# A change to a kernel

A Trainium2 kernel in raw Bass. Each change is traced through the code before it is run; then its result is given, and at the end why.

## The kernel

This version passes the check below. Parts that the changes do not touch are left out, as marked.

~~~python
from contextlib import ExitStack
import math
import concourse.bass as bass
from concourse import mybir
P = 128
D = 256
KT = D // P
TOK = 4096
TILE = 512
SUB = TILE // P
NT = TOK // TILE
E = 16
# ... lines 13 to 15 left out
EPG = E // GROUPS
NB = TOK // P
GT = (3, 3, 2)
NG = len(GT)
TILE0 = [sum(GT[0:g]) for g in range(NG)]
GB = [SUB * n for n in GT]
GMAX = max(GB)
NP = NB // 2
PAIR0 = [2 * t for t in TILE0]
RP = [(4 * n + E) // 4 * 2 for n in GB]
XG_OF = (0, 1, 0)
XQ = 4
YO = 4
GBUF = 4
REST_SCATTER = (2, 1, 1)
REST_GATHER = (0, 0, 0)
PIECES_W = [(0, SH), (SH, SH + 6), (SH + 6, SH + 11), (SH + 11, NU)]
FIRST_NORMALIZE = {("route", 5): 3, ("both", 6): 4, ("both", 8): 5, ("shared", 2): 6, ("shared", 3): 7}
SECOND_NORMALIZE = {("route", 1): 2, ("shared", 2): 3, ("both", 6): 4, ("both", 8): 5, ("route", 10): 6, ("shared", 4): 7}
HEAD = 7
DIRECT = 3
LATE = ((), (10, 11))
PER = 6
WORDS = [(2 * n + PER - 1) // PER for n in RP]
LOGITS = ((0, 0), (1, 0), (0, 2 * P))
ROUND = 8388608.0
SENTINEL = -3.0e38
TAKEN = -2.0e38
LN_EPS = 1e-5
DI = 1024
CT = DI // P
NST = 64
HALF = P // 2
# ... lines 49 to 56 stand in the diff
U32 = mybir.dt.uint32
I32 = mybir.dt.int32
ALU = mybir.AluOpType
ACT = mybir.ActivationFunctionType
AX = mybir.AxisListType
def pairs_of_tiles(eng, body):
    for par in range(2):
        body(par, par)
    with eng.Fori(1, NT // 2 - 1) as i:
        for par in range(2):
            body(i * 2 + par, par)
    for par in range(2):
        body(NT - 2 + par, par)
def more(t, ahead):
    return not isinstance(t, int) or t + ahead < NT
def combine_at(g, b):
    return (13 if g == 0 else 4) + 8 * b // 5
def ffn_events(fresh):
    for r in range(0, 6):
        yield "route", r
    for r in range(0, 2 if fresh else 4):
        yield "shared", r
    for r in range(6, 10):
        yield "both", r
    for r in range(10, 12):
        yield "route", r
    if fresh:
        for r in range(2, 4):
            yield "shared", r
    else:
        yield "shared", 4
    for r in range(12, 16):
        yield "route", r
# ... lines 90 to 101 left out
class Places:
    def __init__(self, nc, label, base):
        self.nc, self.label, self.end, self.of = nc, label, base, {}
    def put(self, name, shape, dt=F32, at=None):
# ... lines 106 to 109 left out
        self.of[name] = start
        return self.nc.alloc_sbuf_tensor_at(f"{self.label}_{name}", shape, dt, offset=start)
def ffn_stage(nc, whole, consts, label, base, banks, src, dst, scratch, w, shared_sems, nth, spots=None):
# ... lines 113 to 132 left out
    wgu = sb("wgu", [P, E, KT, 2 * P])
    wd = sb("wd", [P, E, D])
    xq = sb("xq", [P, XQ, SUB, D])
    yo = sb("yo", [P, YO, TILE])
    xn = sb("xn", [P, NB, D])
    xin = sb("xin", [P, NT, SUB, D])
    gbuf = sb("gbuf", [P, GBUF, 4, D])
    xT = sb("xT", [P, 2, TILE])
# ... lines 141 to 143 left out
    wgu_sh = sb("wgu_sh", [P, SH, KT, 2 * P])
    wd_sh = sb("wd_sh", [P, SH, D])
# ... lines 146 to 168 left out
    wr = sb("wr", [P, KT, E])
# ... lines 170 to 185 left out
    w_in = sems("w_in", len(PIECES_W))
# ... lines 187 to 226 left out
    at_event = {e: k for k, e in enumerate(EVENTS)}
    FINAL = [("shared", 14), ("shared", 15)] + [("shared", r) for r in late]
    ROUTES = [(k, n) for k, (kind, n) in enumerate(EVENTS) if kind in ("route", "both")]
# ... lines 230 to 240 left out
    def unit_table():
        j = yy = 0
        table = []
        for k, (kind, n) in enumerate(EVENTS):
# ... lines 245 to 257 left out
    def sync(sp, other):
        def load_weights(piece):
            a, b = PIECES_W[piece]
            to_gu, to_d = (wgu_sh, wd_sh) if piece == 0 else (wgu[:, a - SH:b - SH], wd[:, a - SH:b - SH])
            sp.dma_start(to_gu.rearrange("p n k c -> p n (k c)"), w["gate_up"][:, a:b, :]).then_inc(w_in[piece], 16)
            sp.dma_start(to_d[:], w["down"][:, a:b, :]).then_inc(w_in[piece], 16)
# ... lines 264 to 411 left out
    def scalar(act, other):
        A = nc.scalar
# ... lines 414 to 419 left out
        def take_xT(k):
            act.wait_ge(xT_in_psum, k + 1)
            A.copy(xT[:, k % 2], turned(k)).then_inc(xT_ready, 1)
        def squash(g):
# ... lines 424 to 426 left out
            bank, col = LOGITS[g]
            A.activation(score_of[g % 2][:, 0:GB[g] * E], hT_bank[bank][:, col:col + GB[g] * E],
# ... lines 429 to 436 left out
        def take_y(g, i, yy):
# ... lines 438 to 441 left out
            A.copy(yo[:, n % YO, :], y_ps[:, yy % 2]).then_inc(y_out, 1)
# ... lines 443 to 454 left out
        for k, (kind, n) in enumerate(EVENTS):
# ... lines 456 to 484 left out
    def vector(dve, other):
# ... lines 486 to 776 left out
        for k, (kind, n) in enumerate(EVENTS):
# ... lines 778 to 812 left out
    def tensor(pe, other):
        T = nc.tensor
        def turn_x(k):
            kind, n = EVENTS[k]
            if kind == "routed":
                load = quad_no(n[0], n[1] // 2)
                pe.wait_ge(q_in[load % XQ], 16 * (load // XQ + 1))
                of = [xq[:, load % XQ, 2 * (n[1] % 2) + s, :] for s in range(2)]
            else:
                pe.wait_ge(xn_ready, SUB * (n // 2 + 1))
                of = [xn[:, 2 * n + s, :] for s in range(2)]
# ... lines 824 to 828 left out
            for s in range(2):
                for d in range(KT):
                    c = (2 * d + s) * P
                    last = T.transpose(turned(k)[:, c:c + P], of[s][:, d * P:(d + 1) * P], ident[:])
# ... lines 833 to 836 left out
        def router(k, r):
# ... lines 838 to 841 left out
            bank, col = LOGITS[g]
            col += 2 * (r - PAIR0[g]) * E
            for s in range(2):
                for d in range(KT):
                    last = T.matmul(hT_bank[bank][:, col + s * E:col + (s + 1) * E], x_of(k, s, d), wr[:, d, :],
                                    start=(d == 0), stop=(d == KT - 1))
            last.then_inc(logits_in_psum, 1)
        def weight(of, e):
            if isinstance(e, int):
                return of[:, e, :]
            return of[:, bass.ds(e, 1), :].rearrange("p o c -> p (o c)")
        def gate_up(j, k, experts):
# ... lines 854 to 856 left out
            if UNITS[j][0] == "routed":
                for s in range(2):
                    for d in range(KT):
                        last = T.matmul(gu_ps[:, j % 2, s * 2 * P:(s + 1) * 2 * P], x_of(k, s, d),
                                        weight(wgu[:, :, d, :], experts[s]), start=(d == 0), stop=(d == KT - 1))
            else:
                for half in range(2):
                    for d in range(KT):
                        last = T.matmul(gu_ps[:, j % 2, half * 2 * P:(half + 1) * 2 * P],
                                        wgu_sh[:, experts[0], d, half * P:(half + 1) * P],
                                        xT[:, k % 2, 2 * d * P:2 * (d + 1) * P], start=(d == 0), stop=(d == KT - 1))
# ... lines 868 to 873 left out
        def down(j, yy, experts):
# ... lines 875 to 884 left out
            for s in range(2):
                for i in units:
                    last = T.matmul(y_ps[:, yy % 2, s * D:(s + 1) * D], hT[:, i % 4, s * P:(s + 1) * P],
# ... lines 888 to 907 left out
        for k, (kind, n) in enumerate(EVENTS):
# ... lines 909 to 917 left out
            if kind == "routed" and n == (0, 0):
                pe.wait_ge(score_ready, NG)
                next(other, None)
                for piece in range(1, len(PIECES_W)):
                    pe.wait_ge(w_in[piece], 32)
            for u in range(UNITS_OF[kind]):
                if j == 0:
                    pe.wait_ge(w_in[0], 32)
# ... lines 926 to 954 left out
def attn_stage(nc, whole, consts, label, first, banks, src, dst, scratch, w, used):
    ident = consts["ident"]
    places = Places(nc, label, first["places"].end)
    old = first["places"].of
# ... lines 959 to 962 left out
    xu_ps, zy_ps, mm_ps, y_ps = banks
    K = 1024
    win_hi = sb("win_hi", [P, KT, NCOL], F32R, "wgu")
    xs = sb("xs", [P, 2, CT, TILE], F32, "wgu", 18 * K)
    win_lo = sb("win_lo", [P, KT, NCOL], F32R, "wgu", 50 * K)
    wout = sb("wout", [P, CT, 2, D], F32R, "wgu", 68 * K)
    x_ln = sb("x_ln", [P, SUB, D], F32, "wgu", 84 * K)
    xn = sb("xn", [P, SUB, D], F32, "wgu", 88 * K)
    bo_hi = sb("bo_hi", [P, 2, SUB, P], F32R, "xn", 20 * K)
    bo_lo = sb("bo_lo", [P, 2, SUB, P], F32R, "xn", 24 * K)
    X_hi = sb("X_hi", [P, DI], F32R, "xn", 28 * K)
    xT_lo = sb("xT_lo", [P, 2, KT, TILE], F32R, "xin")
    g = sb("g", [P, 4, TILE], F32, "xin", 8 * K)
    bc = sb("bc", [P, 2, TILE], F32, "xin", 16 * K)
    S = sb("S", [P, DI], F32, "xin", 20 * K)
    S_split = sb("S_split", [P, DI], F32R, "xin", 24 * K)
    sz = sb("sz", [P, DI], F32, "xin", 28 * K)
    ynT_hi = sb("ynT_hi", [P, CT, P], F32R, "gbuf")
    ynT_lo = sb("ynT_lo", [P, CT, P], F32R, "gbuf", 4 * K)
    x_res = sb("x_res", [P, SUB, D], F32, "gbuf", 8 * K)
    m_hi = sb("m_hi", [P, 2, SUB, P], F32R, "xT")
    m_lo = sb("m_lo", [P, 2, SUB, P], F32R, "xT", 4 * K)
    yn = sb("yn", [P, DI], F32, "xT", 8 * K)
    X_lo = sb("X_lo", [P, DI], F32R, "xT", 12 * K)
    c_twice = sb("c_twice", [P, 2, TILE], F32R, "score0")
    c_rest = sb("c_rest", [P, 2, TILE], F32R, "score0", 4 * K)
    tap0 = sb("tap0", [P, TILE], F32, "score0", 8 * K)
    m_full = sb("m_full", [P, SUB, P], F32, "score0", 10 * K)
    rows_a = sb("rows_a", [P, CT * NST + 2 * NST], F32, "gbuf", 4 * K)
    xT_hi = sb("xT_hi", [P, 2, KT, TILE], F32R)
    raw = sb("raw", [P, 2, TAPS - 1 + TILE])
    taps = sb("taps", [P, CT, TAPS])
    vecs = sb("vecs", [P, 3, CT])
    bias_out = sb("bias_out", [P, D])
# ... lines 997 to 1009 left out
    ones = raw[:].rearrange("p a t -> p (a t)")[:, 4 * P:5 * P]
    carry = sb("carry", [P, CT, TAPS - 1])
    ybn = sb("ybn", [P, 2, 6])
    ymv = sb("ymv", [P, 2])
    yvar = sb("yvar", [P, 1])
    yrstd = sb("yrstd", [P, 1])
    yneg = sb("yneg", [P, 1])
    ynb = sb("ynb", [P, 1])
    ga = sb("ga", [P, PAIRS])
    rates_a, row_a = rows_a[:, 0:CT * NST], rows_a[:, CT * NST:CT * NST + NST]
    grow_a = rows_a[:, CT * NST + NST:]
    gx, gb, gc, gh = (S[:, i * P:(i + 1) * P] for i in range(4))
    gbc = S[:, 4 * P:6 * P].rearrange("p (k t) -> p k t", k=2)
    gs = S_split[:, 0:PAIRS].bitcast(F32)
    pick = sb("pick", [P, 2])
    names = """raw_blank row_exp ga_exp rate_ready w_in0 w_in1 small_in rate_in a_in ga_in w_out w_hi w_lo w_lo_v init_p init_v init_a x_in ln_read var_ready rstd_ready
        xn_ready xT_in_psum xT_hi_ready xT_lo_ready bc_in_psum bc_copied g_ready g_hi_ready g_lo_ready bo_in_psum
        bo_hi_ready bo_lo_ready m_in_psum m_masked m_hi_ready m_lo_ready xp_in_psum raw_ready tap0_ready conv_done
        xs_ready X_in_psum X_hi_ready X_lo_ready z_in_psum z_ready y_in_psum y_gated yvar_ready ynb_ready yn_ready
        yn_in_psum ynT_hi_ready ynT_lo_ready out_in_psum out_added u_in_psum S_ready S_hi_ready S_lo_ready
        res_in res_biased stored chain pchain flag_sum flag_ready bias_in_psum
        gx_out gbc_out gbc_in gx_in gh_ready pair_done gchain""".split()
    s = {n: sem(n) for n in names}
    def after(eng, name, count):
        if not isinstance(count, int) or count > 0:
            eng.wait_ge(s[name], count)
    def final(c):
        return isinstance(c, int) and c == SUB * NT - 1
    def settle(eng):
        eng.wait_ge(s["init_p"], INIT_P)
    src_v = src.rearrange("(s p) d -> p s d", p=P)
    dst_v = dst.rearrange("(s p) d -> p s d", p=P)
    HALF_COL = NCOL // 2
    PIECES = [(HALF_COL, NCOL), (0, HALF_COL)]
    SPLIT = [(0, 3 * P), (3 * P, HALF_COL)]
    stage = xs[:].rearrange("p a c t -> p (a c t)")
    win_raw = [stage[:, n * KT * HALF_COL:(n + 1) * KT * HALF_COL].rearrange("p (k c) -> p k c", k=KT) for n in range(2)]
    wout_raw = stage[:, KT * NCOL:KT * NCOL + CT * D].rearrange("p (c d) -> p c d", c=CT)
    xg = scratch["x_rows"]
    bcg = scratch["bc_rows"]
    INIT_P = 16
    def sync(sp, after_it):
        def load_x(t):
            if isinstance(t, int):
                if t:
                    sp.wait_ge(s["ln_read"], t)
                sp.dma_start(x_ln[:], src_v[:, t * SUB:(t + 1) * SUB, :]).then_inc(s["x_in"], 16)
            else:
                at = sp.snap(t * SUB)
                sp.wait_ge(s["ln_read"], t)
                sp.dma_start(x_ln[:], src_v[:, bass.ds(at, SUB), :]).then_inc(s["x_in"], 16)
        sp.dma_start(rate[0:HALF, :], w["A"][0, :].rearrange("(n o) -> n o", o=1)).then_inc(s["rate_in"], 16)
        sp.dma_start(rate[HALF:P, :], w["A"][0, :].rearrange("(n o) -> n o", o=1)).then_inc(s["rate_in"], 16)
        sp.dma_start(taps[:], w["conv_w"]).then_inc(s["small_in"], 16)
        for i, name in enumerate(("conv_b", "ln_w", "ln_b")):
            sp.dma_start(vecs[:, i, :], w[name]).then_inc(s["small_in"], 16)
        sp.dma_start(ga[:], w["A_pairs"]).then_inc(s["ga_in"], 16)
        sp.dma_start(rates_a.rearrange("p (j n) -> p j n", n=NST),
                     w["A"].rearrange("(j p) n -> p j n", p=P)).then_inc(s["a_in"], 16)
        sp.dma_start(row_a, w["A"][0, :].partition_broadcast(P)).then_inc(s["a_in"], 16)
        yield
        sp.wait_ge(first["stored"][0], 16)
        load_x(0)
        yield
        sp.dma_start(win_raw[0], w["in_proj"][:, :, PIECES[0][0]:PIECES[0][1]]).then_inc(s["w_in0"], 16)
        sp.dma_start(win_raw[1], w["in_proj"][:, :, PIECES[1][0]:PIECES[1][1]]).then_inc(s["w_in1"], 16)
        sp.dma_start(wout_raw, w["out_proj"]).then_inc(s["w_out"], 16)
        sp.wait_ge(first["stored"][1], 16)
        load_x(1)
        yield
        sp.wait_ge(s["flag_ready"], 1)
        general = sp.value_load(flag[0:1, 0:1], min_val=0, max_val=1)
        def tile_of(v, t):
            if isinstance(t, int):
                return v[:, t * SUB:(t + 1) * SUB, :]
            return v[:, bass.ds(sp.snap(t * SUB), SUB), :]
        def keep_bc(t, par):
            settle(sp)
            with sp.If(general == 1):
                sp.wait_ge(s["bc_copied"], 2 * (t + 1))
                sp.dma_start(bcg[par], bc[:]).then_inc(s["gbc_out"], 16)
# ... lines 1091 to 1096 left out
        def load_res(t):
            settle(sp)
            of = tile_of(src_v, t)
            after(sp, "stored", 16 * t)
            sp.dma_start(x_res[:], of).then_inc(s["res_in"], 16)
        def tile(t, par):
            if more(t, 2):
                load_x(t + 2)
            for q in range(SUB):
                if isinstance(t, int):
# ... lines 1107 to 1111 left out
                with sp.If(general == 1):
# ... lines 1113 to 1118 left out
                    with sp.Fori(0, PAIRS) as pair:
                        for c in range(2):
                            if c == 0:
                                sp.wait_ge(s["gx_out"], sent)
                            sp.dma_start(gx[c * HALF:(c + 1) * HALF, :],
                                         xg[bass.ds(pair * 2 + c, 1), :].broadcast_to([HALF, P])).then_inc(s["gx_in"], 16)
                        sp.wait_ge(s["pair_done"], 1)
                        sp.sem_clear(s["pair_done"])
                if q == 0:
                    if not (isinstance(t, int) and t == 0):
# ... lines 1129 to 1132 left out
            if isinstance(t, int) and t == 1:
# ... lines 1134 to 1136 left out
            if isinstance(t, int) and t == NT - 2:
# ... lines 1138 to 1147 left out
    def gpsimd(pool, after_it):
# ... lines 1149 to 1163 left out
        lo, hi = slice(0, HALF), slice(HALF, P)
        kw = dict(channel_multiplier=0, allow_small_or_imprecise_dtypes=True)
        make(G.iota(expo[lo, 0, 0:HALF], [[-1, HALF]], base=HALF // 2, **kw))
        make(G.memset(expo[lo, 0, HALF:P], 0.0))
        make(G.iota(expo[hi, 0, :], [[-1, P]], base=HALF + HALF // 2, **kw))
        make(G.iota(expo[lo, 1, 0:HALF], [[1, HALF]], base=-(HALF // 2), **kw))
        make(G.memset(expo[lo, 1, HALF:P], 0.0))
        make(G.memset(expo[hi, 1, 0:HALF], 0.0))
        make(G.iota(expo[hi, 1, HALF:P], [[1, HALF]], base=-(HALF // 2), **kw))
# ... lines 1173 to 1180 left out
        make(G.affine_select(out=pick[:, 0:1], in_=ones[:, 0:1], compare_op=ALU.is_ge, fill=0.0, base=HALF - 1,
                             pattern=[[0, 1]], channel_multiplier=-1))
        make(G.affine_select(out=pick[:, 1:2], in_=ones[:, 0:1], compare_op=ALU.is_ge, fill=0.0, base=-HALF,
# ... lines 1184 to 1187 left out
        def scale_bc(t, par, parts=range(4)):
            pool.wait_ge(s["bc_copied"], 2 * (t + 1))
            for i in parts:
                G.tensor_tensor(g[:, i, :].rearrange("p (q t) -> p q t", q=SUB),
                                bc[:, i % 2, :].rearrange("p (q t) -> p q t", q=SUB),
# ... lines 1193 to 1196 left out
        def first_tap(t, par, j):
            new_chain()
            settle(pool)
            pool.wait_ge(s["raw_ready"], CT * t + j + 1)
            after(pool, "tap0_ready", CT * t + j)
            before = raw[:, j % 2, 0:TAPS - 1]
            end = raw[:, j % 2, TILE:TILE + TAPS - 1]
# ... lines 1204 to 1209 left out
            link(G.tensor_scalar(tap0[:], raw[:, j % 2, 0:TILE], taps[:, j, 0:1], None, ALU.mult))
# ... lines 1211 to 1239 left out
        def rest_of_S(c):
            with pool.If(general == 0):
                pool.wait_ge(s["S_hi_ready"], c + 1)
                G.tensor_tensor(S_split[0:HALF], S[0:HALF], S_split[0:HALF].bitcast(F32), ALU.subtract).then_inc(s["S_lo_ready"], 1)
        def tile(t, par):
            nx = 1 - par
            for q in range(SUB):
                c = SUB * t + q
                if more(t, 1):
                    first_tap(t + 1, nx, 2 * q + 1)
# ... lines 1250 to 1253 left out
                if q == SUB - 1 and more(t, 1):
                    settle(pool)
                    rest_of_m(t + 1, nx)
# ... lines 1257 to 1268 left out
                if q == 0 and more(t, 1):
                    scale_bc(t + 1, nx)
                if q < SUB - 1 and more(t, 1):
                    first_tap(t + 1, nx, 2 * q + 2)
                if q == 0:
                    settle(pool)
                    pool.wait_ge(s["res_in"], 16 * (t + 1))
                    G.tensor_tensor(x_res[:], x_res[:], bias_out[:].unsqueeze(1).broadcast_to([P, SUB, D]),
                                    ALU.add).then_inc(s["res_biased"], 1)
                if q == SUB - 1 and more(t, 2):
                    first_tap(t + 2, par, 0)
                if q == 1 and more(t, 2):
                    rstd_of(t + 2)
            if isinstance(t, int) and t == NT - 2:
                next(after_it, None)
        pairs_of_tiles(pool, tile)
    def scalar(act, after_it):
        A = nc.scalar
        act.wait_ge(s["rate_in"], 32)
        A.activation(rate[:], rate[:], ACT.Exp).then_inc(s["init_a"], 1)
        yield
        act.wait_ge(s["a_in"], 32)
        A.activation(grow_a, row_a, ACT.Exp).then_inc(s["row_exp"], 1)
        act.wait_ge(s["ga_in"], 16)
        A.activation(ga[:], ga[:], ACT.Exp).then_inc(s["ga_exp"], 1)
        act.wait_ge(s["ga_exp"], 1)
        A.activation(ga[:], ga[:], ACT.Exp, scale=-1.0).then_inc(s["init_a"], 1)
        act.wait_ge(s["rate_ready"], 1)
        act.wait_ge(s["init_p"], INIT_P)
        A.activation(tab[:], expo, ACT.Exp, scale=rate[:, 0:1]).then_inc(s["init_a"], 1)
        act.wait_ge(s["init_a"], 3)
        A.mul(tab[0:HALF, 0:2, HALF:P], ones[0:HALF, 0:P].rearrange("p (i t) -> p i t", i=2), 0.0).then_inc(s["init_a"], 1)
        A.mul(tab[HALF:P, 1, 0:HALF], ones[HALF:P, 0:HALF], 0.0).then_inc(s["init_a"], 1)
        A.activation(chunk_decay[:], rate[:], ACT.Exp, scale=float(P)).then_inc(s["init_a"], 1)
        def round_w(n):
            a, b = PIECES[n]
            act.wait_ge(s[f"w_in{n}"], 16)
            A.copy(win_hi[:, :, a:b], win_raw[n]).then_inc(s["w_hi"], 1)
        def round_xT(t, par):
# ... lines 1308 to 1316 stand in the diff
        def round_bo(t, par):
            act.wait_ge(s["bo_in_psum"], t + 1)
            A.copy(bo_hi[:, par].rearrange("p q t -> p (q t)"), mm_ps[:, 0, :]).then_inc(s["bo_hi_ready"], 1)
        def round_m(t, par):
            act.wait_ge(s["m_masked"], t + 1)
            A.copy(m_hi[:, par], m_full[:]).then_inc(s["m_hi_ready"], 1)
        def copy_xp(t, par, j):
            act.wait_ge(s["xp_in_psum"], CT * t + j + 1)
            after(act, "conv_done", CT * t + j - 1)
            A.copy(raw[:, j % 2, TAPS - 1:], mm_ps[:, j % 2, :])
            if isinstance(t, int) and t == 0:
                A.copy(carry[:, j, :], mm_ps[:, j % 2, TILE - (TAPS - 1):])
            A.activation(xs[:, par, j, :], mm_ps[:, j % 2, :], ACT.Identity, bias=vecs[:, 0, j:j + 1],
                         scale=taps[:, j, TAPS - 1:TAPS]).then_inc(s["raw_ready"], 1)
        def silu_x(t, par, j):
            act.wait_ge(s["conv_done"], CT * t + j + 1)
            A.activation(xs[:, par, j, :], xs[:, par, j, :], ACT.Silu).then_inc(s["xs_ready"], 1)
        def round_ynT(c):
            act.wait_ge(s["yn_in_psum"], c + 1)
            after(act, "out_in_psum", c)
            A.copy(ynT_hi[:].rearrange("p c t -> p (c t)"), zy_ps[:].rearrange("p b t -> p (b t)")).then_inc(s["ynT_hi_ready"], 1)
        def round_X(c):
            act.wait_ge(s["X_in_psum"], c + 1)
            after(act, "y_in_psum", c)
            A.copy(X_hi[:], xu_ps[:].rearrange("p b t -> p (b t)")).then_inc(s["X_hi_ready"], 1)
        def normalize_y(c):
            act.wait_ge(s["ynb_ready"], c + 1)
            A.activation(yn[:], yn[:], ACT.Identity, bias=ynb[:, 0:1], scale=yrstd[:, 0:1]).then_inc(s["yn_ready"], 1)
        def silu_z(c):
            act.wait_ge(s["z_in_psum"], c + 1)
            after(act, "y_gated", c)
            A.activation(sz[:], zy_ps[:].rearrange("p b t -> p (b t)"), ACT.Silu).then_inc(s["z_ready"], 1)
        yield
# ... lines 1350 to 1362 left out
        for j in range(CT):
            ins = A.activation(wout[:, j, 0, :], wout_raw[:, j, :], ACT.Identity, scale=vecs[:, 1, j:j + 1])
# ... lines 1365 to 1373 left out
        A.copy(bias_out[:], y_ps[:, 0, 0:D]).then_inc(s["init_a"], 1)
# ... lines 1375 to 1392 left out
        def tile(t, par):
            nx = 1 - par
            for q in range(SUB):
                c = SUB * t + q
                late = q == 0 and more(t, 1)
                if not (isinstance(c, int) and c == 0) and not late:
# ... lines 1399 to 1401 left out
                if more(t, 1):
                    copy_xp(t + 1, nx, 2 * q + 1)
                if q == 3 and more(t, 2):
                    round_xT(t + 2, par)
                if not final(c):
                    with act.If(general == 0):
                        act.wait_ge(s["y_in_psum"], c + 1)
                        act.wait_ge(s["S_ready"], c + 1)
                        A.copy(S_split[:], S[:]).then_inc(s["S_hi_ready"], 1)
                if late and not (isinstance(c, int) and c == 0):
# ... lines 1412 to 1418 left out
                if more(t, 1):
                    silu_x(t + 1, nx, 2 * q)
                    if q == 0:
                        with act.If(general == 1):
                            settle(act)
                            act.wait_ge(s["gbc_out"], 16 * (t + 1))
                            copy_bc(t + 1, nx, 0)
                        with act.Else():
                            settle(act)
                            copy_bc(t + 1, nx, 0)
                        copy_bc(t + 1, nx, 1)
                    if q == 1:
                        round_g(t + 1, nx)
                    if q == 2:
                        round_bo(t + 1, nx)
                if q < SUB - 1:
                    if more(t, 1):
                        copy_xp(t + 1, nx, 2 * q + 2)
# ... lines 1437 to 1439 left out
                    if more(t, 1):
                        round_X(c + 1)
                        silu_z(c + 1)
                        silu_x(t + 1, nx, 2 * q + 1)
                        if q == 2:
                            round_m(t + 1, nx)
# ... lines 1446 to 1449 left out
                else:
                    if more(t, 1):
                        silu_x(t + 1, nx, 2 * q + 1)
# ... lines 1453 to 1460 left out
    def vector(dve, after_it):
# ... lines 1462 to 1486 left out
        def rest_of_xT(t, par):
            dve.wait_ge(s["xT_hi_ready"], t + 1)
            V.tensor_tensor(xT_lo[:, par], mm_ps[:], xT_hi[:, par].bitcast(F32), ALU.subtract).then_inc(s["xT_lo_ready"], 1)
# ... lines 1490 to 1492 left out
        def rest_of_bo(t, par):
            dve.wait_ge(s["bo_hi_ready"], t + 1)
            V.tensor_tensor(bo_lo[:, par].rearrange("p q t -> p (q t)"), mm_ps[:, 0, :],
                            bo_hi[:, par].rearrange("p q t -> p (q t)").bitcast(F32), ALU.subtract).then_inc(s["bo_lo_ready"], 1)
        def mask_m(t, par):
# ... lines 1498 to 1500 left out
            V.copy_predicated(m_full[:], causal[:].unsqueeze(1).broadcast_to([P, SUB, P]),
                              mm_ps[:, 1, :].rearrange("p (q t) -> p q t", q=SUB)).then_inc(s["m_masked"], 1)
        def convolve(t, par, j, since=1, to=TAPS - 1):
            new_chain()
            if isinstance(t, int) and t == 0:
                dve.wait_ge(s["raw_blank"], 3)
                dve.wait_ge(s["raw_ready"], CT * t + j + 1)
# ... lines 1508 to 1511 left out
            for k in range(since, to):
                ins = V.scalar_tensor_tensor(out=acc, in0=raw[:, j % 2, k:k + TILE], scalar=taps[:, j, k:k + 1], in1=acc,
# ... lines 1514 to 1522 left out
        def add_out(t, c, q):
            dve.wait_ge(s["out_in_psum"], c + 1)
            dve.wait_ge(s["res_biased"], t + 1)
            V.tensor_tensor(x_res[:, q, :], xu_ps[:, 0, 0:D], x_res[:, q, :], ALU.add).then_inc(s["out_added"], 1)
# ... lines 1527 to 1536 left out
        rates3 = rates_a.rearrange("p (j n) -> p j n", n=NST)
        link(V.tensor_tensor(rates3, rates3, row_a.unsqueeze(1).broadcast_to([P, CT, NST]), ALU.not_equal))
# ... lines 1539 to 1544 left out
        V.tensor_scalar(flag[:], mm_ps[:, 1, TILE - 1:TILE], 0.5, None, ALU.is_gt).then_inc(s["flag_ready"], 1)
# ... lines 1546 to 1580 left out
        for j in range(CT):
            ins = V.scalar_tensor_tensor(out=wout[:, j, 1, :], in0=wout_raw[:, j, :], scalar=vecs[:, 1, j:j + 1],
# ... lines 1583 to 1587 left out
        def statistics_y(c):
            new_chain()
            dve.wait_ge(s["y_gated"], c + 1)
            link(V.bn_stats(ybn[:, 0, :], yn[:, 0:TILE]))
            link(V.bn_stats(ybn[:, 1, :], yn[:, TILE:2 * TILE]))
# ... lines 1593 to 1595 left out
        def tile(t, par):
            nx = 1 - par
            for q in range(SUB):
                c = SUB * t + q
                start = isinstance(c, int) and c == 0
# ... lines 1601 to 1636 left out
                if more(t, 1):
                    convolve(t + 1, nx, 2 * q)
# ... lines 1639 to 1647 left out
                if q < SUB - 1:
                    if q == 2 and more(t, 1):
                        rest_of_bo(t + 1, nx)
                    statistics_y(c)
                    if q == 2 and more(t, 1):
                        mask_m(t + 1, nx)
                    if q == 1:
                        add_out(t, c - 1, q - 1)
                    if more(t, 1):
                        convolve(t + 1, nx, 2 * q + 1)
# ... lines 1658 to 1665 left out
                    if q == 1 and more(t, 1):
                        rest_of_g(t + 1, nx)
                    if q == 2 and more(t, 2):
                        normalize(t + 2)
                    rest_of_X(c + 1)
                    if q == 0 and not more(t, 1):
                        next(after_it, None)
                else:
                    if more(t, 2):
                        rest_of_xT(t + 2, par)
                    if more(t, 1):
                        convolve(t + 1, nx, 2 * q + 1)
                    add_out(t, c - 1, q - 1)
                    statistics_y(c)
                    if more(t, 1):
                        rest_of_X(c + 1)
            if isinstance(t, int) and t >= NT - 2:
                next(after_it, None)
        pairs_of_tiles(dve, tile)
        rest_of_ynT(SUB * NT - 1)
        next(after_it, None)
        add_out(NT - 1, SUB * NT - 1, SUB - 1)
    def tensor(pe, after_it):
        def product(out, w_hi, w_lo, x_hi, x_lo, start, stop):
            nc.tensor.matmul(out, w_hi, x_hi, start=start, stop=False)
            nc.tensor.matmul(out, w_hi, x_lo, start=False, stop=False)
            return nc.tensor.matmul(out, w_lo, x_hi, start=False, stop=stop)
        def transpose_xn(t):
            pe.wait_ge(s["xn_ready"], SUB * (t + 1))
            after(pe, "raw_ready", CT * t)
            for k in range(KT):
                for i in range(SUB):
                    last = nc.tensor.transpose(mm_ps[:, k, i * P:(i + 1) * P], xn[:, i, k * P:(k + 1) * P], ident[:])
            last.then_inc(s["xT_in_psum"], 1)
        def project(out, col, par):
            for k in range(KT):
                last = product(out, win_hi[:, k, col:col + P], win_lo[:, k, col:col + P], xT_hi[:, par, k, :],
# ... lines 1703 to 1714 stand in the diff
        def decays(t, par):
            pe.wait_ge(s["raw_ready"], CT * t + (CT if isinstance(t, int) and t == 0 else 6))
            pe.wait_ge(s["g_ready"], 4 * (t + 1))
            pe.wait_ge(s["g_lo_ready"], t + 1)
            for q in range(SUB):
                last = nc.tensor.transpose(mm_ps[:, 0, q * P:(q + 1) * P], g[:, 2, q * P:(q + 1) * P], ident[:])
            last.then_inc(s["bo_in_psum"], 1)
            for q in range(SUB):
                a = q * P
                last = nc.tensor.matmul(mm_ps[:, 1, a:a + P], g[:, 0, a:a + P], g[:, 1, a:a + P], start=True, stop=True)
            last.then_inc(s["m_in_psum"], 1)
        def transpose_yn(c):
            pe.wait_ge(s["z_ready"], min(c + 2, SUB * NT) if isinstance(c, int) else c + 2)
            pe.wait_ge(s["yn_ready"], c + 1)
            for j in range(CT):
                last = nc.tensor.transpose(zy_ps[:, j // SUB, (j % SUB) * P:(j % SUB + 1) * P], yn[:, j * P:(j + 1) * P], ident[:])
            last.then_inc(s["yn_in_psum"], 1)
        def project_out(c):
            if isinstance(c, int) and c == 0:
                pe.wait_ge(s["w_lo_v"], 3)
            pe.wait_ge(s["ynT_lo_ready"], c + 1)
            pe.wait_ge(s["S_ready"], min(c + 2, SUB * NT - 1) if isinstance(c, int) else c + 2)
            for j in range(CT):
                for i in range(2):
                    nc.tensor.matmul(xu_ps[:, 0, 0:D], ynT_hi[:, j, :], wout[:, j, i, :], start=(j == 0 and i == 0), stop=False)
                last = nc.tensor.matmul(xu_ps[:, 0, 0:D], ynT_lo[:, j, :], wout[:, j, 0, :], start=False,
                                        stop=(j == CT - 1))
            last.then_inc(s["out_in_psum"], 1)
        def project_z(c, par, q, n):
            if n == 0:
                after(pe, "ynT_lo_ready", c - 1)
            col = COL_Z + n * TILE
            for k in range(KT):
                xh, xl = xT_hi[:, par, k, q * P:(q + 1) * P], xT_lo[:, par, k, q * P:(q + 1) * P]
                last = product(zy_ps[:, n, :], xh, xl, win_hi[:, k, col:col + TILE], win_lo[:, k, col:col + TILE],
                               k == 0, k == KT - 1)
            if n == 1:
                last.then_inc(s["z_in_psum"], 1)
        def transpose_x(t, c, par, q):
            if q == 0:
                pe.wait_ge(s["xs_ready"], CT * (t + 1))
            if isinstance(c, int) and c < 2:
                after(pe, "S_ready", c)
            for j in tuple(range(SUB, CT)) + tuple(range(SUB)):
                if j == 0 and not (isinstance(c, int) and c < 2):
                    pe.wait_ge(s["out_added"], c - 1)
                last = nc.tensor.transpose(xu_ps[:, j // SUB, (j % SUB) * P:(j % SUB + 1) * P],
                                           xs[:, par, j, q * P:(q + 1) * P], ident[:])
            last.then_inc(s["X_in_psum"], 1)
        pe.wait_ge(s["init_v"], 1)
        pe.wait_ge(s["init_p"], INIT_P)
        nc.tensor.matmul(mm_ps[:, 1, TILE - 1:TILE], consts["ones"][:], flag_f[:, 0:1],
                         start=True, stop=True).then_inc(s["flag_sum"], 1)
        yield
        pe.wait_ge(s["flag_ready"], 1)
        yield
        transpose_xn(0)
        yield
        pe.wait_ge(s["w_lo_v"], 1)
# ... lines 1774 to 1780 stand in the diff
        yield
        pe.wait_ge(first["part_out"], NP)
        pe.wait_ge(s["w_out"], 16)
        pe.wait_ge(s["small_in"], 64)
        for j in range(CT):
            last = nc.tensor.matmul(y_ps[:, 0, 0:D], vecs[:, 2, j:j + 1].broadcast_to([P, P]), wout_raw[:, j, :],
                                    start=(j == 0), stop=(j == CT - 1))
        last.then_inc(s["bias_in_psum"], 1)
        for j in range(3, CT):
            project_x(0, 0, j, "raw_ready", j - 1)
        decays(0, 0)
        pe.wait_ge(s["bo_lo_ready"], 1)
        pe.wait_ge(s["m_masked"], 1)
        transpose_xn(1)
        project_z(0, 0, 0, 0)
        transpose_x(0, 0, 0, 0)
        project_z(0, 0, 0, 1)
        for j in range(2):
            project_x(1, 1, j, "xT_lo_ready", 2)
        pe.wait_ge(s["init_a"], 7)
        general = pe.value_load(flag[0:1, 0:1], min_val=0, max_val=1)
        def tile(t, par):
            nx = 1 - par
            for q in range(SUB):
                c = SUB * t + q
                start = isinstance(c, int) and c == 0
                first = par == 0 and q == 0
                late = q == 0 and more(t, 1)
                if not start and not late:
                    transpose_yn(c - 1)
                pe.wait_ge(s["X_lo_ready"], c + 1)
                with pe.If(general == 1):
                    nc.tensor.matmul(xu_ps[:, 0, 0:2], ident[:], pick[:], start=True, stop=True).then_inc(s["u_in_psum"], 1)
                if not final(c):
                    with pe.Else():
                        if q == 0:
                            pe.wait_ge(s["bo_lo_ready"], t + 1)
                        for n in range(2):
                            cols = slice(n * TILE, (n + 1) * TILE)
# ... lines 1820 to 1823 left out
                with pe.If(general == 1):
                    with pe.Fori(0, PAIRS) as pair:
                        pe.wait_ge(s["gh_ready"], 1)
                        pe.sem_clear(s["gh_ready"])
                        nc.tensor.matmul(y_ps[:].rearrange("p b t -> p (b t)")[:, bass.ds(pair * 2, 2)], gh, pick[:],
                                         start=True, stop=True).then_inc(s["pair_done"], 1)
                    nc.tensor.matmul(y_ps[:, 1, TILE - 2:TILE], gh, pick[:], start=True, stop=True).then_inc(s["y_in_psum"], 1)
                with pe.Else():
                    if q == 0:
                        pe.wait_ge(s["m_lo_ready"], t + 1)
                    if not first:
                        pe.wait_ge(s["S_lo_ready"], c)
                    for n in range(2):
                        cols = slice(n * TILE, (n + 1) * TILE)
                        last = product(y_ps[:, n, :], m_hi[:, par, q, :], m_lo[:, par, q, :], X_hi[:, cols], X_lo[:, cols],
                                       True, first)
                        if not first:
                            ca = slice(q * P, (q + 1) * P)
                            nc.tensor.matmul(y_ps[:, n, :], c_twice[:, par, ca], S_split[:, cols], start=False, stop=False)
                            last = nc.tensor.matmul(y_ps[:, n, :], c_rest[:, par, ca], S_split[:, cols],
                                                    start=False, stop=True)
                    last.then_inc(s["y_in_psum"], 1)
                if not more(t, 1) and q in (1, 2):
                    settle(pe)
                    next(after_it, None)
                if not start and late:
                    transpose_yn(c - 1)
                if q == 0 and more(t, 1):
                    project_bc(t + 1, nx)
                if q == 2 and more(t, 1):
                    decays(t + 1, nx)
                if q == 3 and more(t, 2):
                    transpose_xn(t + 2)
                if not start:
                    project_out(c - 1)
                if not more(t, 1) and q in (1, 2):
# ... lines 1860 to 1866 stand in the diff
                        project_x(t + 1, nx, 6, "bo_lo_ready", t + 2)
                if q == 3 and more(t, 1):
                    project_z(c + 1, nx, 0, 0)
                if q == 3 and more(t, 2):
                    project_x(t + 2, par, 0, "xT_lo_ready", t + 3)
                if q < SUB - 1:
                    project_z(c + 1, par, q + 1, 0)
                    if not more(t, 1) and q == 0:
                        settle(pe)
                        next(after_it, None)
                    transpose_x(t, c + 1, par, q + 1)
                    project_z(c + 1, par, q + 1, 1)
                elif more(t, 1):
                    transpose_x(t + 1, c + 1, nx, 0)
# ... lines 1881 to 1887 stand in the diff
                        project_x(t + 1, nx, 7, "m_masked", t + 2)
                if q == 3 and more(t, 2):
                    project_x(t + 2, par, 1, "xT_lo_ready", t + 3)
                if not more(t, 1) and q < 2:
                    next(after_it, None)
        pairs_of_tiles(pe, tile)
        transpose_yn(SUB * NT - 1)
        project_out(SUB * NT - 1)
    return dict(sync=sync, gpsimd=gpsimd, scalar=scalar, vector=vector, tensor=tensor, places=places)
def second_spots(first, attn):
    K = 1024
    spots = dict(first)
    spots.update(xin=attn["xs"], xn=attn["g"], xT=attn["x_ln"], wgu=attn["win_lo"], wd=attn["win_hi"], xq=attn["m_hi"],
                 yo=attn["c_twice"], gbuf=attn["bo_hi"], sg=attn["xT_lo"] + 4 * K, h=attn["xT_lo"] + 6 * K,
                 hT=attn["xT_hi"] + 4 * K, wgu_sh=attn["tap0"], wd_sh=first["wd_sh"])
    def fill(at, limit, names):
        end = at
        for name, floats in names:
            spots[name] = end
            end += (floats * 4 + 31) // 32 * 32
        if end > at + limit:
            raise ValueError("too small a gap")
    rows, groups = GMAX * E, GMAX * GROUPS
    fill(attn["xn"], 4 * K, [("score0", rows), ("score1", rows), ("sc", rows), ("pmax", 2 * groups), ("pmin", 2 * groups),
                             ("top1", groups), ("mid1", groups), ("mid2", groups), ("gsum", groups)])
    fill(attn["x_res"] + 4 * K, 4 * K, [("grank", groups), ("beats", groups), ("gmask", groups), ("seek", GMAX * (E + 4)),
                                        ("found", GMAX * (E + 4)), ("top8", GMAX * 8), ("mask", rows)])
    fill(attn["raw"], 4 * K, [("wt", rows), ("tsum", GMAX), ("counts", 2 * rows), ("tot", rows), ("run", rows)])
    fill(attn["xT_hi"], 4 * K, [("s8", GMAX * 8), ("si", 3 * GMAX * 4)])
    return spots
def program(nc, x, in_proj, out_proj, conv_w, conv_b, ln_w, ln_b, A, A_pairs, gate_up, down, router, e_bias, out):
    def scratch(name, shape):
        return nc.dram_tensor(name, shape, F32, kind="Internal").ap()
    x1, x2 = scratch("x1", [TOK, D]), scratch("x2", [TOK, D])
# ... lines 1922 to 1924 left out
    with ExitStack() as whole:
# ... lines 1926 to 1948 left out
        rows = dict(xg=[scratch(f"xg{g}", [2 * RP[g] * P, D]) for g in range(2)],
                    yg=[scratch(f"yg{g}", [2 * RP[g] * P, D]) for g in range(NG)])
        shared_sems = {}
        base = (nc.sbuf_base + 31) // 32 * 32
        banks = [whole.enter_context(nc.psum_tensor(f"ps{i}", [P, 2, TILE], F32)) for i in range(4)]
        f1 = ffn_stage(nc, whole, consts, "f1", base, banks, x, x1, rows, ffn_w, shared_sems, 0)
        at = attn_stage(nc, whole, consts, "at", f1, banks, x1, x2,
                        dict(x_rows=scratch("x_rows", [DI, P]), bc_rows=scratch("bc_rows", [2, P, 2, TILE])), attn_w,
                        [s for name, s in shared_sems.items() if not name.startswith(("scattered", "gathered"))])
        f2 = ffn_stage(nc, whole, consts, "f2", base, banks, x2, out, rows, ffn_w, shared_sems, 1,
                       second_spots(f1["places"].of, at["places"].of))
        def all_stages(eng, name):
            last = f2[name](eng, iter(()))
            middle = at[name](eng, last)
            for _ in f1[name](eng, middle):
                pass
            for _ in middle:
                pass
            for _ in last:
                pass
        with nc.Block() as block:
            @block.sync
            def _(sp):
                all_stages(sp, "sync")
            @block.gpsimd
            def _(pool):
                all_stages(pool, "gpsimd")
            @block.scalar
            def _(act):
                all_stages(act, "scalar")
            @block.vector
            def _(dve):
                all_stages(dve, "vector")
            @block.tensor
            def _(pe):
                all_stages(pe, "tensor")
def kernel(**inputs):
    import numpy as np
    import concourse.bacc as bacc
    from concourse.bass_utils import run_bass_kernel_spmd
    i = {name: np.asarray(a) for name, a in inputs.items()}
    def channels(name):
        a = i[name].reshape(CT, P, -1).transpose(1, 0, 2)
# ... lines 1992 to 1999 stand in the diff
    down = np.concatenate([i[ffn + "sh_down_w"].reshape(D, SH, P).transpose(1, 0, 2), i[ffn + "down_w"]])
    arrays = dict(
        x=i[attn + "x"].reshape(TOK, D),
        in_proj=w_in.reshape(NCOL, KT, P).transpose(2, 1, 0),
        out_proj=i[attn + "out_proj_w"].reshape(D, CT, P).transpose(2, 1, 0),
        conv_w=channels(attn + "conv_w"),
        conv_b=channels(attn + "conv_b"),
        ln_w=channels(attn + "ln_w"),
        ln_b=channels(attn + "ln_b"),
        A=i[attn + "A_param"].reshape(DI, NST),
        A_pairs=i[attn + "A_param"].reshape(PAIRS, P).T,
        gate_up=np.stack([gate, up], 1).reshape(NU, 2, P, KT, P).transpose(4, 0, 3, 1, 2).reshape(P, NU, 2 * D),
        down=down.transpose(2, 0, 1),
        router=i[ffn + "router_weight"].reshape(E, KT, P).transpose(2, 1, 0),
        e_bias=i[ffn + "e_bias"],
    )
    nc = bacc.Bacc("TRN2", target_bir_lowering=False, num_devices=1)
    args, data = [], {}
    for name, a in arrays.items():
        data[f"in_{name}"] = np.ascontiguousarray(a)
        args.append(nc.dram_tensor(f"in_{name}", a.shape, mybir.dt.from_np(a.dtype), kind="ExternalInput").ap())
    args.append(nc.dram_tensor("out", (TOK, D), F32, kind="ExternalOutput").ap())
    program(nc, *args)
    result = run_bass_kernel_spmd(nc, [data], core_ids=[0])
    return result.results[0]["out"].reshape(i[attn + "x"].shape)
~~~

## The check

Each version is built for the chip and then run in the instruction-level simulator with its race detector on. The run must end, and the outputs must be finite and agree with the reference within bounds. A version can fail by a data race, a semaphore race, a deadlock, NaN or inf, wrong values, a read of memory that it has not written, or a refusal by the build. The simulator fills memory that was never written with NaN and refuses most reads of bytes that still belong to an earlier tile. The race detector takes semaphore waits and drains, with what follows from them, as order. Queue order serves between TensorE's matmuls and transposes, except in the row-tile case below; on another engine it does not order a compute instruction's write after an earlier compute instruction's read, whatever the distance. It also counts as data races, when nothing orders them, two engines on one PSUM bank and 32-partition quadrant, reads included; two matmuls from different row tiles of one tiling mode into one bank and quadrant; and two Pool instructions in which different Q7 cores both read or both write the same 16 partitions, the cores being counted from each operand's start partition. A wait on an engine's compute instruction covers its earlier compute instructions. Most reads of SBUF or PSUM bytes last written under another tensor's name are refused, padding included.

## Change 1, to the kernel above

~~~diff
--- before.py
+++ after.py
@@ -49,8 +49,8 @@
 TAPS = 4
 BATCH = 4
 PAIRS = DI // 2
-COL_Z, COL_BC, COL_CB = DI, 2 * DI, 2 * DI + P
-NCOL = 2 * DI + 2 * P
+COL_Z, COL_BC = DI, 2 * DI
+NCOL = 2 * DI + P
 MAX_RATE = 1.25
 F32 = mybir.dt.float32
 F32R = mybir.dt.float32r
@@ -1308,9 +1308,11 @@
             act.wait_ge(s["xT_in_psum"], t + 1)
             A.copy(xT_hi[:, par], mm_ps[:]).then_inc(s["xT_hi_ready"], 1)
         def copy_bc(t, par, i):
-            act.wait_ge(s["bc_in_psum"], 2 * t + i + 1)
+            act.wait_ge(s["bc_in_psum"], t + 1)
             after(act, "g_ready", 4 * t)
-            A.copy(bc[:, i, :], mm_ps[:, i, :]).then_inc(s["bc_copied"], 1)
+            of = mm_ps[i * HALF:(i + 1) * HALF, 0, :]
+            A.copy(bc[0:HALF, i, :], of)
+            A.copy(bc[HALF:P, i, :], of).then_inc(s["bc_copied"], 1)
         def round_g(t, par):
             act.wait_ge(s["g_ready"], 4 * (t + 1))
             A.copy(c_twice[:, par, :], g[:, 3, :]).then_inc(s["g_hi_ready"], 1)
@@ -1703,12 +1705,11 @@
                                xT_lo[:, par, k, :], k == 0, k == KT - 1)
             return last
         def project_bc(t, par):
-            for i, col in enumerate((COL_BC, COL_CB)):
-                if isinstance(t, int) and t == 0:
-                    pe.wait_ge(s["xT_lo_ready"], 1)
-                else:
-                    pe.wait_ge(s["raw_ready"], CT * t + i + 1)
-                project(mm_ps[:, i, :], col, par).then_inc(s["bc_in_psum"], 1)
+            if isinstance(t, int) and t == 0:
+                pe.wait_ge(s["xT_lo_ready"], 1)
+            else:
+                pe.wait_ge(s["raw_ready"], CT * t + 1)
+            project(mm_ps[:, 0, :], COL_BC, par).then_inc(s["bc_in_psum"], 1)
         def project_x(t, par, j, before, count):
             pe.wait_ge(s[before], count)
             project(mm_ps[:, j % 2, :], j * P, par).then_inc(s["xp_in_psum"], 1)
@@ -1774,7 +1775,7 @@
         project_bc(0, 0)
         yield
         pe.wait_ge(s["w_lo_v"], 2)
-        project_x(0, 0, 0, "bc_copied", 1)
+        project_x(0, 0, 0, "bc_copied", 2)
         project_x(0, 0, 1, "bc_copied", 2)
         yield
         project_x(0, 0, 2, "raw_ready", 1)
@@ -1860,7 +1861,7 @@
                     next(after_it, None)
                 if more(t, 1):
                     if q == 0:
-                        project_x(t + 1, nx, 2, "bc_copied", 2 * (t + 1) + 1)
+                        project_x(t + 1, nx, 2, "bc_copied", 2 * (t + 2))
                     if q == 1:
                         project_x(t + 1, nx, 4, "raw_ready", CT * (t + 1) + 3)
                     if q == 2:
@@ -1881,7 +1882,7 @@
                     project_z(c + 1, nx, 0, 1)
                 if more(t, 1):
                     if q == 0:
-                        project_x(t + 1, nx, 3, "bc_copied", 2 * (t + 1) + 2)
+                        project_x(t + 1, nx, 3, "raw_ready", CT * (t + 1) + 2)
                     if q == 1:
                         project_x(t + 1, nx, 5, "raw_ready", CT * (t + 1) + 4)
                     if q == 2:
@@ -1992,8 +1993,6 @@
         return a if a.shape[2] > 1 else a[:, :, 0]
     attn, ffn = "L0_attn_", "L0_ffn_"
     w_in = i[attn + "in_proj_w"]
-    w_b, w_c = w_in[COL_BC:COL_BC + NST], w_in[COL_BC + NST:COL_BC + 2 * NST]
-    w_in = np.concatenate([w_in[:COL_BC], w_b, w_b, w_c, w_c])
     halves = (SH, P, D)
     gate = np.concatenate([i[ffn + "sh_gate_w"].reshape(halves), i[ffn + "gate_w"]])
     up = np.concatenate([i[ffn + "sh_up_w"].reshape(halves), i[ffn + "up_w"]])
~~~

### Trace

1. The hunks, in order.
- Constants: `COL_CB` goes and `NCOL` falls from 2304 to 2176. This moves `HALF_COL`, `PIECES`, `SPLIT`, `win_hi`, `win_lo`, `win_raw` and `wout_raw`.
- `copy_bc`: waits `bc_in_psum >= t + 1`. Two ScalarE copies from one half of `mm_ps` bank 0 fill both halves of `bc[:, i]`, and only the second increments `bc_copied`.
- `project_bc`: one product into bank 0, one `bc_in_psum` increment, one wait.
- Prologue: `project_x(0, 0, 0, ...)` waits for `bc_copied` 2 in place of 1.
- Tile, q = 0: `project_x(.., 2, ..)` waits `bc_copied >= 2 * (t + 2)`. `project_x(.., 3, ..)` waits `raw_ready >= CT * (t + 1) + 2`.
- Host: the duplication of the B and C rows goes.

2. Host layout. The old order was x, z, B, B, C, C in 2048 + 256 rows. The new one passes `w_in` whole, to be reshaped to `(NCOL, KT, P)` with `NCOL` = 2048 + 128. Could the input have more rows than the old slices took? The old slices end at `COL_BC + 2 * NST` = 2176 and use every kind of row this stage needs (x, z, B, C). The input's shape is not printed, but 2176 agrees with those slices. Columns 2048:2112 are B and 2112:2176 are C.

3. Space and bounds. `win_hi` is 2 * 2176 * 4 = 17408 bytes from 0, and `xs` starts at 18432. `win_lo` runs from 51200 to 68608, and `wout` starts at 69632. Both fit. The staging area holds 4352 floats of `in_proj` and then 2048 of `out_proj`, so 6400 of the 8192 in `xs`. Each `win_raw` has 2 * 1088 = 2176 floats, and the second ends at 4352, where `wout_raw` begins. In the second FFN, `wd` takes 16 * 256 * 4 = 16384 bytes at `win_hi`, and `wgu` takes 32768 at `win_lo`. Their addresses stand, and their sizes do not depend on `NCOL`.

4. Do the weight pieces still arrive before use? `PIECES` is now (1088, 2176) and (0, 1088). `project_bc(0, 0)` follows `pe.wait_ge(s["w_lo_v"], 1)` and reads 2048:2176, inside piece 0 as before. `project_x` for j = 0, 1, 2 reads 0:384, exactly `SPLIT[0]`, after `w_lo_v` 2. Later x blocks reach 1024, inside piece 1. `project_z` reads 1024:2048 over both pieces, as it did with the boundary at 1152. The lines producing `w_lo_v` are left out. The printed boundaries preserve which block depends on which piece.

5. Values. `project(mm_ps[:, 0, :], COL_BC, par)` puts B on partitions 0-63 and C on 64-127 of bank 0. For i = 0, `of` is partitions 0-63, copied into `bc[0:64, 0]` and `bc[64:128, 0]`. For i = 1, partitions 64-127 go to both halves of `bc[:, 1]`. This equals the old B, B and C, C images. `scale_bc` reads `bc[:, i % 2, :]` on all 128 partitions, all written.

6. Is the cross-half copy legal? ScalarE reads PSUM and writes fp32 SBUF. Starts are 0 and 64, with 64 partitions each and 512 elements. The Trainium skill's SBUF page says an operand has its own start address and that partitions come from dim 0. Input and output thus have separate starts, with one channel count of 64. No later dim steps a partition.

7. `bc_copied` counts. Each `copy_bc` still adds one, so tile t ends at 2(t + 1). Pool's `pool.wait_ge(s["bc_copied"], 2 * (t + 1))` and sync's equal wait in `keep_bc` keep their sense. Is the first copy covered, with no increment? The second follows it on ScalarE, and a wait on an engine's compute instruction covers its earlier compute instructions. Both halves are ordered.

8. `bc_in_psum` counts. Tile 0 gives 1, tile 1 gives 2, tile 7 gives 8. `copy_bc(0, 0, i)` needs 1 and `copy_bc(7, 1, i)` needs 8. In the loop, t = 2 calls `copy_bc(3, 1, i)` needing 4, given by the fourth `project_bc`. Nothing clears it in printed lines, and no other printed wait uses it.

9. Bank 0, steady. For t' = t + 1, `project_x(t', .., 0)` filled bank 0. `copy_xp(t', .., 0)` frees it with `raw_ready` 8t' + 1, which `project_bc` waits for. The next writer is `project_x(t', nx, 2)`, needing `bc_copied` 2(t + 2) = 2(t' + 1): both reads of bank 0 are done. The old 2(t + 1) + 1 would have let PE overwrite C; the new number covers it. For t = 0 it is 4, for t = 2 it is 8, for t = 6 it is 16, the final total.

10. Bank 1, steady. `project_x(t', .., 1)` filled it, and the old second product no longer touches it. The next writer is j = 3, waiting `raw_ready` 8t' + 2, given by the last instruction of `copy_xp(t', nx, 1)`. For t = 0 that is 10. j = 5 then waits 8t' + 4, after `copy_xp` 3. VectorE reads bank 1 in `mask_m` and `rest_of_xT`; `project_x` 7 waits `m_masked` and 0 and 1 wait `xT_lo_ready`. Those stand.

11. Prologue banks. `project_bc(0, 0)` waits `xT_lo_ready` 1, after which both engines have finished bank 0. j = 0 into bank 0 waits `bc_copied` 2, and j = 1 into bank 1 waits the same. j = 2 waits `raw_ready` 1 and j = 3 waits 2. All covered.

12. Deadlock at q = 0? PE issues `project_bc(t + 1)`, then waits for both copies. ScalarE at q = 0 runs `copy_xp(t + 1, nx, 1)`, `silu_x`, then `copy_bc` 0 and 1 together, then `copy_xp(t + 1, nx, 2)`. `copy_bc` 1 needs only the same `bc_in_psum` and `g_ready` 4(t + 1), from the preceding tile. Nothing in it needs `project_x` 2. `copy_xp` 1 needs data PE issued before. With `general == 1`, the extra `gbc_out` wait precedes copy 0 and concerns the preceding tile. No cycle appears.

13. Deadlock in the prologue? PE's j = 0 now needs the second copy. If ScalarE put `copy_xp(0, 0, 0)` between the two `copy_bc` calls, it would hang. Those calls lie in left-out lines, so the printed text gives no such order; the tile body pairs them.

14. Side orders carried by the removed wait and increment. Overwriting `g` and `c_twice` is ordered behind PE's earlier reads through `bc_in_psum`, `bc_copied` and `g_ready`. The surviving increment is on the bc product, and the removed product stood directly next to it with no other PE work between. Earlier decays and y products stay covered. `bc` itself is overwritten after `g_ready` 4t, ahead of the first half copy too.

15. Weighing. The riskiest new access is the second read of bank 0, for C, against `project_x` 2; `"bc_copied", 2 * (t + 2)` closes it. Bank 1 is closed by `raw_ready` + 2. What remains is the hidden prologue order on ScalarE and the input's row count, neither pointing to a fault. The forecast is that the version passes.

Verdict before the run: it passes the check (chance of passing: 90 in 100).

### Result

The version failed with a data race.

~~~text
RaceCondition: Single-core race (core 0)
READ(at_xs_148) without proper synchronization with prior op WRITE(at_xs_148) which is Activation instruction #411, but this READ is only synchronized with Activation instructions through #409.
Prior Instruction I-5591 : ACT Activation out=[dt.float32@at_xs_148_set+4096:[[8192, 128], [1, 512]]] in=[dt.float32@ps2_set:[[1024, 128], [1, 512]], dt.float32@at_vecs_177_set:[[24, 128], [1, 1]], dt.float32@at_taps_176_set+3:[[32, 128], [1, 1]], 0] func=ActivationFunctionType.Identity  update:S[at_raw_ready]++1
Current Instruction I-8924 : DVE TensorScalarPtr wait:S[at_w_hi]>=3 out=[dt.float32r@at_wout_150_set+256:[[4096, 128], [1, 256]]] in=[dt.float32@at_xs_148_set+4352:[[8192, 128], [1, 256]], dt.float32@at_vecs_177_set+8:[[24, 128], [1, 1]], dt.float32@at_wout_150_set:[[4096, 128], [1, 256]]] op0=AluOpType.mult reverse0=False op1=AluOpType.subtract reverse1=False apply_transpose=False is_tensor_scalar_addr=False is_scalar_tensor_tensor=True is_tensor_tensor_scan=False negate_second_output=False 
~~~

## Trying a fix

The message's prior write is `copy_xp(1, 1, 0)`: ScalarE fills `xs[:, 1, 0, :]`, floats 4096 to 4607. The current read is VectorE's `wout_raw[:, 0, :]`, now floats 4352 to 4607, used to form `wout[:, 0, 1, :]`. Its `w_hi` wait of 3 does not cover that write, which destroys staged weights. `wout_raw` starts at `KT * NCOL`; lowering `NCOL` from 2304 to 2176 moved it from 4608 to 4352. The old start was exactly the end of x block 0 of tile 1, which the prologue fills early. Step 3 checked only the staging extent. The repair can keep `wout_raw` off that block. Fixing its start at `(CT + 1) * TILE` = 4608 does so for every reader, without delaying ScalarE. `win_raw` stays packed.

~~~diff
--- before.py
+++ after.py
@@ -1045,5 +1045,5 @@
     stage = xs[:].rearrange("p a c t -> p (a c t)")
     win_raw = [stage[:, n * KT * HALF_COL:(n + 1) * KT * HALF_COL].rearrange("p (k c) -> p k c", k=KT) for n in range(2)]
-    wout_raw = stage[:, KT * NCOL:KT * NCOL + CT * D].rearrange("p (c d) -> p c d", c=CT)
+    wout_raw = stage[:, (CT + 1) * TILE:(CT + 1) * TILE + CT * D].rearrange("p (c d) -> p c d", c=CT)
     xg = scratch["x_rows"]
     bcg = scratch["bc_rows"]
~~~

`wout_raw` again occupies floats 4608 to 6655 of 8192, the bytes it had before the change, so `copy_xp(1, 1, 0)` ends just below it. Its DMA and its readers keep their old places and waits. `win_raw` still ends at 4352, leaving 256 unused floats. The remaining risk is a second fault in left-out prologue lines, such as their order of `copy_bc` and `copy_xp`, or in the shifted second `win_raw` piece. The printed bounds make that unlikely. Chance of passing: 88 in 100.

The patched version passed the check.

The pass bears out that moving `wout_raw` alone removes the failure. The patched version was not run on a chip. The patch cures the fault: `wout_raw` and tile 1's x block 0 no longer share bytes. The second `win_raw` piece, floats 2176 to 4351, still shares 4096 to 4351 with that block, as the old piece shared 4096 to 4607. The order there rests on left-out lines, and the check found no race in it. It adds no wait, keeps the single B and C product, and gives up only the packed layout, leaving floats 4352 to 4607 between `win_raw` and `wout_raw` without staged weights. The try's "256 unused floats" holds only for the staging: x block 0 of tile 1 is written there.

## Why change 1 failed

The rule is the check's: accesses by two engines to the same bytes, at least one of them a write, need an order that semaphore waits or drains give. In the passing kernel the protection was the address, since `KT * NCOL` was exactly `(CT + 1) * TILE`. The Trainium skill's architecture page says engines run in parallel and synchronize only through semaphores. A chip could therefore compute the low part of `wout` from convolution data (not run).

The trace in hindsight. Step 3 went wrong. It added up "6400 of the 8192 in `xs`" and checked only that the pieces stay apart, treating the staging area as free space. It assumed that nothing writes `xs` while `wout_raw` is still read.

The printed code argues against that. PE's prologue runs `project_x(1, 1, j, "xT_lo_ready", 2)` for j = 0 and 1, and ScalarE's tile body starts at `copy_xp(t + 1, nx, 2 * q + 1)`, that is at j = 1. So j = 0 of tile 1 is copied before the loop, while the staging area may still be in use.

Step 14 looked for orders carried by removed waits but not for separation carried by an address. Step 15 then ranked only PSUM accesses and two hidden matters as risks. The PSUM and semaphore counts in steps 7 to 11 agree with the code.

To carry over. When a constant that sizes one buffer changes, recompute every view whose start derives from it, and compare the new range with each live slot of the buffer it aliases. Where they overlap, look for the waits that order the accesses. Fitting inside the allocation does not show that the bytes are free while the view is still read.
